# Earlier start of the output projection at the end of the state scan, with its PSUM banks, the routing-table and gating order, and the GpSimd note writes rearranged

A Trainium2 kernel in raw Bass, reviewed for correctness before it was run.

## The reference

~~~python
import numpy as np
import jax
import jax.numpy as jnp
def _softmax(x, axis=-1):
    return jax.nn.softmax(x, axis=axis)
def _gelu(x):
    return jax.nn.gelu(x, approximate=True)
def _silu(x):
    return jax.nn.silu(x)
def _sigmoid(x):
    return jax.nn.sigmoid(x)
def _layernorm(x, axis=-1, eps=1e-05):
    m = jnp.mean(x, axis=axis, keepdims=True)
    v = jnp.var(x, axis=axis, keepdims=True)
    return (x - m) / jnp.sqrt(v + eps)
def _scatter_add(tgt, idx, src, axis=0):
    return tgt.at[idx].add(src)
def _segment_sum(src, seg, n):
    return jax.ops.segment_sum(src, seg, n)
kernel_name = 'mk_adaln_d1_jaxref_r8_ff7227'
def setup_inputs(seed: int=0):
    np.random.seed(seed)
    _w = jnp.asarray
    def _L0_attn_setup():
        import jax, jax.numpy as jnp
        import numpy as np
        B_, L_, DM, DIN, DXB, DS, DC, DTR = (2, 512, 256, 512, 128, 16, 4, 128)
        key = jax.random.key(seed)
        ks = jax.random.split(key, 12)
        s = lambda k, shape, sc=0.02: jax.random.normal(k, shape, jnp.float32) * sc
        dt = jnp.exp(jax.random.uniform(ks[9], (DIN,), jnp.float32) * (np.log(0.1) - np.log(0.001)) + np.log(0.001))
        bdt = dt + jnp.log(-jnp.expm1(-dt))
        A_log = jnp.log(jnp.tile(jnp.arange(1, DS + 1, dtype=jnp.float32), (DIN, 1)))
        return {'hidden_states': jax.random.normal(ks[0], (B_, L_, DM), jnp.float32), 'Wx': s(ks[1], (DXB, DM)), 'bx': jnp.zeros((DXB,), jnp.float32), 'Wz': s(ks[2], (DIN, DM)), 'bz': jnp.zeros((DIN,), jnp.float32), 'conv_w': s(ks[3], (DIN, 1, DC), 0.2), 'conv_b': jnp.zeros((DIN,), jnp.float32), 'WB': s(ks[4], (DXB, DM)), 'WC': s(ks[5], (DIN, DM)), 'Wdt_down': s(ks[6], (DTR, DM)), 'Wdt': s(ks[7], (DIN, DTR), DTR ** (-0.5)), 'bdt': bdt, 'A_log': A_log, 'D': jnp.ones((DIN,), jnp.float32), 'Wout': s(ks[8], (DM, DIN)), 'bout': jnp.zeros((DM,), jnp.float32)}
    _L0_attn_in = _L0_attn_setup()
    def _L0_ffn_setup():
        import jax, jax.numpy as jnp
        import numpy as np
        NUM_EXPERTS = 8
        TOP_K = 2
        EMB = 256
        MLP = 512
        B, S = (4, 128)
        key = jax.random.key(seed)
        ks = jax.random.split(key, 5)
        scale_x = 1.0
        return {'x': jax.random.normal(ks[0], (B, S, EMB), dtype=jnp.float32), 'gate_kernel': jax.random.normal(ks[1], (EMB, NUM_EXPERTS), dtype=jnp.float32) / np.sqrt(EMB), 'w0_kernel': jax.random.normal(ks[2], (NUM_EXPERTS, EMB, MLP), dtype=jnp.float32) / np.sqrt(EMB), 'w1_kernel': jax.random.normal(ks[3], (NUM_EXPERTS, EMB, MLP), dtype=jnp.float32) / np.sqrt(EMB), 'wo_kernel': jax.random.normal(ks[4], (NUM_EXPERTS, MLP, EMB), dtype=jnp.float32) / np.sqrt(MLP)}
    _L0_ffn_in = _L0_ffn_setup()
    _L0_c = _w((lambda *s: np.random.randn(*s).astype(np.float32) * 0.05)(2, 256))
    _L0_wmod = _w((lambda *s: np.random.randn(*s).astype(np.float32) * 0.05)(256, 6 * 256) * 256 ** (-0.5))
    _d = {'L0_attn_hidden_states': _L0_attn_in['hidden_states'], 'L0_attn_Wx': _L0_attn_in['Wx'], 'L0_attn_bx': _L0_attn_in['bx'], 'L0_attn_Wz': _L0_attn_in['Wz'], 'L0_attn_bz': _L0_attn_in['bz'], 'L0_attn_conv_w': _L0_attn_in['conv_w'], 'L0_attn_conv_b': _L0_attn_in['conv_b'], 'L0_attn_WB': _L0_attn_in['WB'], 'L0_attn_WC': _L0_attn_in['WC'], 'L0_attn_Wdt_down': _L0_attn_in['Wdt_down'], 'L0_attn_Wdt': _L0_attn_in['Wdt'], 'L0_attn_bdt': _L0_attn_in['bdt'], 'L0_attn_A_log': _L0_attn_in['A_log'], 'L0_attn_D': _L0_attn_in['D'], 'L0_attn_Wout': _L0_attn_in['Wout'], 'L0_attn_bout': _L0_attn_in['bout'], 'L0_ffn_gate_kernel': _L0_ffn_in['gate_kernel'], 'L0_ffn_w0_kernel': _L0_ffn_in['w0_kernel'], 'L0_ffn_w1_kernel': _L0_ffn_in['w1_kernel'], 'L0_ffn_wo_kernel': _L0_ffn_in['wo_kernel'], 'L0_c': _L0_c, 'L0_wmod': _L0_wmod}
    _x0 = _d['L0_attn_hidden_states']
    _d['L0_attn_hidden_states'] = jax.random.normal(jax.random.fold_in(jax.random.key(seed), 1), (2, 1024, 256), dtype=_x0.dtype)
    del _x0
    return _d
def reference(L0_attn_hidden_states, L0_attn_Wx, L0_attn_bx, L0_attn_Wz, L0_attn_bz, L0_attn_conv_w, L0_attn_conv_b, L0_attn_WB, L0_attn_WC, L0_attn_Wdt_down, L0_attn_Wdt, L0_attn_bdt, L0_attn_A_log, L0_attn_D, L0_attn_Wout, L0_attn_bout, L0_ffn_gate_kernel, L0_ffn_w0_kernel, L0_ffn_w1_kernel, L0_ffn_wo_kernel, L0_c, L0_wmod):
    def _L0_attn_ref(hidden_states, Wx, bx, Wz, bz, conv_w, conv_b, WB, WC, Wdt_down, Wdt, bdt, A_log, D, Wout, bout):
        import jax, jax.numpy as jnp
        import numpy as np
        B_, L_, DM, DIN, DXB, DS, DC, DTR = (2, 512, 256, 512, 128, 16, 4, 128)
        b, l, dm = hidden_states.shape
        din, ds = A_log.shape
        dxb = Wx.shape[0]
        nBh = dxb // ds
        nCh = din // ds
        ng = nCh // nBh
        ch = din // nCh
        x = hidden_states @ Wx.T + bx
        z = hidden_states @ Wz.T + bz
        A = -jnp.exp(A_log)
        Bm = (hidden_states @ WB.T).reshape(b, l, nBh, ds)
        Bm = jnp.repeat(Bm, ng, axis=2)
        Cm = (hidden_states @ WC.T).reshape(b, l, nCh, ds)
        dt_lin = hidden_states @ Wdt_down.T @ Wdt.T + bdt
        delta = jax.nn.softplus(dt_lin + bdt)
        x = jnp.repeat(x.reshape(b, l, nBh, ds), ng, axis=2).reshape(b, l, din)
        xc = x.transpose(0, 2, 1)
        xc = jax.lax.conv_general_dilated(xc, conv_w, (1,), [(DC - 1, 0)], dimension_numbers=('NCH', 'OIH', 'NCH'), feature_group_count=din)
        u = jax.nn.silu(xc + conv_b[None, :, None]).transpose(0, 2, 1)
        u_t = u.transpose(1, 0, 2)
        d_t = delta.transpose(1, 0, 2)
        B_t = Bm.transpose(1, 0, 2, 3)
        C_t = Cm.transpose(1, 0, 2, 3)
        def step(h, inp):
            ut, dt_, bt, ct = inp
            dA = jnp.exp(dt_[..., None] * A)
            dBu = ((dt_ * ut).reshape(b, nCh, ch, 1) * bt[:, :, None, :]).reshape(b, din, ds)
            h = dA * h + dBu
            y = (h.reshape(b, nCh, ch, ds) * ct[:, :, None, :]).sum(-1).reshape(b, din)
            return (h, y)
        h0 = jnp.zeros((b, din, ds), hidden_states.dtype)
        _, ys = jax.lax.scan(step, h0, (u_t, d_t, B_t, C_t))
        y = ys.transpose(1, 0, 2)
        y = (y + u * D) * jax.nn.silu(z)
        return y @ Wout.T + bout
    def _L0_ffn_ref(x, gate_kernel, w0_kernel, w1_kernel, wo_kernel):
        import jax, jax.numpy as jnp
        import numpy as np
        NUM_EXPERTS = 8
        TOP_K = 2
        EMB = 256
        MLP = 512
        B, S = (4, 128)
        gate_logits = jnp.einsum('bsd,de->bse', x, gate_kernel)
        top_k_weights, top_k_indices = jax.lax.top_k(gate_logits, TOP_K)
        top_k_weights = jax.nn.softmax(top_k_weights.astype(jnp.float32), axis=-1).astype(x.dtype)
        one_hot = jax.nn.one_hot(top_k_indices, NUM_EXPERTS, dtype=x.dtype)
        combine = jnp.einsum('bsk,bske->bse', top_k_weights, one_hot)
        h0 = jnp.einsum('bsd,edm->bsem', x, w0_kernel)
        h1 = jnp.einsum('bsd,edm->bsem', x, w1_kernel)
        inter = jax.nn.silu(h0) * h1
        out = jnp.einsum('bse,bsem,emd->bsd', combine, inter, wo_kernel)
        return out
    x = L0_attn_hidden_states
    mod = (_silu(L0_c) @ L0_wmod).reshape(L0_c.shape[0], 6, 1, -1)
    sa, ca, ga, sb, cb, gb = (mod[:, 0], mod[:, 1], mod[:, 2], mod[:, 3], mod[:, 4], mod[:, 5])
    ga = (2 * (ga >= 0) - 1) * jnp.maximum(jnp.abs(ga), 0.25)
    gb = (2 * (gb >= 0) - 1) * jnp.maximum(jnp.abs(gb), 0.25)
    h = _layernorm(x, axis=-1) * (1 + ca) + sa
    x = x + ga * _L0_attn_ref(h, L0_attn_Wx, L0_attn_bx, L0_attn_Wz, L0_attn_bz, L0_attn_conv_w, L0_attn_conv_b, L0_attn_WB, L0_attn_WC, L0_attn_Wdt_down, L0_attn_Wdt, L0_attn_bdt, L0_attn_A_log, L0_attn_D, L0_attn_Wout, L0_attn_bout)
    h = _layernorm(x, axis=-1) * (1 + cb) + sb
    x = x + gb * _L0_ffn_ref(h, L0_ffn_gate_kernel, L0_ffn_w0_kernel, L0_ffn_w1_kernel, L0_ffn_wo_kernel)
    return x
_drawn_inputs = setup_inputs
def setup_inputs(seed=0):
    import zlib
    import numpy as np
    out = dict(_drawn_inputs(seed))
    spreads = {'L0_attn_bx': (0.0, 0.8),
     'L0_attn_bz': (0.0, 0.8),
     'L0_attn_conv_b': (0.0, 0.8),
     'L0_attn_D': (1.0, 0.6),
     'L0_attn_bout': (0.0, 2.0)}
    factors = {'L0_attn_Wx': 8.0,
     'L0_attn_Wz': 8.0,
     'L0_attn_conv_w': 8.0,
     'L0_attn_WB': 8.0,
     'L0_attn_WC': 8.0,
     'L0_attn_Wdt_down': 8.0,
     'L0_attn_Wdt': 8.0,
     'L0_attn_bdt': 8.0,
     'L0_attn_A_log': 8.0,
     'L0_attn_Wout': 8.0,
     'L0_ffn_gate_kernel': 8.0,
     'L0_ffn_w0_kernel': 8.0,
     'L0_ffn_w1_kernel': 8.0,
     'L0_ffn_wo_kernel': 8.0}
    for name, (base, spread) in spreads.items():
        noise = np.random.default_rng([zlib.crc32(name.encode()), seed]).standard_normal(out[name].shape)
        drawn = base * np.exp(spread * noise) if base else spread * noise
        out[name] = jnp.asarray(drawn.astype(out[name].dtype))
    for name, factor in factors.items():
        out[name] = (out[name] * factor).astype(out[name].dtype)
    return out
~~~

## The kernel before

This version passed the check below.

Parts that the change does not touch are left out, as marked.

~~~python
import itertools
from contextlib import ExitStack
import numpy as np
import concourse.bass as bass
from concourse import mybir
F32 = mybir.dt.float32
BF16 = mybir.dt.bfloat16
U32 = mybir.dt.uint32
I32 = mybir.dt.int32
ALU = mybir.AluOpType
ACT = mybir.ActivationFunctionType
AX = mybir.AxisListType
P = 128
NB = 2
L = 1024
DM = 256
DIN = 512
DXB = 128
DS = 16
DC = 4
NE = 8
MLP = 512
T = NB * L
NT = T // P
NTB = L // P
KD = DM // P
CH = DIN // P
HF = 512
BLK = P // DS
NG = NB * CH
GS = NG * DS
HC = P // DS
HB = P // (DIN // DXB) // DS
PARTS = 3
KM = MLP // P
LAG = 4
RC = 4
HR = 4
PR = 2
SHARED = (2, 6, 10, 14)
OWN = DS - len(SHARED)
NS = (2 * T - NE) // P + NE
EPS = 1e-5
XW = DM + 5
BX, CB, BDT, DD, BZ, CW, AL = 0, CH, 2 * CH, 3 * CH, 4 * CH, 5 * CH, 5 * CH + CH * DC
NCOL = AL + DIN // BLK
CI8, CIS, CYW, CTRI = P, P + NE, P + NE + NS, P + NE + NS + 2 * P - BLK
SPAIRS = (NS - 3) // 2
RT = T + P
XR = NE * RT + 8 * P
NQ = 4
TQ = NT // NQ
NX = NS - NE
assert NS % 2 and NS - T * 2 // P <= 8
def adaln_mamba_moe(nc, x, cols, rows, consts, sels, cT, wmod, wx, wz, wB, wC, wdd, wdt, wout, gate, w0, w1, wo, out):
    ctx = ExitStack()
    with ctx:
        def sb(name, shape, dt=F32):
            return ctx.enter_context(nc.sbuf_tensor(name, shape, dt))
        def sem(name):
            return ctx.enter_context(nc.semaphore(name))
        xs_dram = nc.dram_tensor("expert_in_scratch", (XR, XW), F32, kind="Internal").ap()
        rows_dram = nc.dram_tensor("mod_rows_scratch", (NB, 4 * DM), F32, kind="Internal").ap()
        B_dram = nc.dram_tensor("B_parts_scratch", (NG, PARTS, 32, L), BF16, kind="Internal").ap()
        A_dram = nc.dram_tensor("A_scratch", (DIN, DS), F32, kind="Internal").ap()
        C_dram = nc.dram_tensor("C_scratch", (NB * DIN, L), F32, kind="Internal").ap()
        du_dram = nc.dram_tensor("du_scratch", (NG, P, L), F32, kind="Internal").ap()
        PS = ctx.enter_context(nc.psum_tensor("PS", [P, 8, HF], F32))
# ... lines 69 to 106 left out
        Y = sb("Y", [P, NB * CH * L])
        POOL = 2 * NE * KD * MLP + NT * XW
# ... lines 109 to 172 left out
        ohp = take(2 * NT * NE).rearrange("p (q i t n) -> p q i t n", q=NQ, i=2, t=TQ)
        ohs = take(NT * NE, BF16).rearrange("p (t n) -> p t n", t=NT)
        sums = take(NQ * NE, BF16).rearrange("p (q n) -> p q n", q=NQ)
        gsum = take(NQ * NE).rearrange("p (q n) -> p q n", q=NQ)
# ... lines 177 to 179 left out
        e_rows = take(NE)
        place = take(NT * NE).rearrange("p (t n) -> p t n", t=NT)
        posf = take(2 * NT).rearrange("p (q i t) -> p q i t", q=NQ, i=2)
        cnt = take(NE)
        cnti = take(NE, I32)
# ... lines 185 to 190 left out
        wo_sb = Y[:, :].rearrange("p (e k n) -> p e k n", e=NE, k=KM)
        take = carve(uT[:, :, :].rearrange("p c n -> p (c n)"), NB * CH * L)
        xg = take(2 * XW).rearrange("p (r n) -> p r n", r=2)
        xgT = take(2 * KD * P).rearrange("p (r k n) -> p r k n", r=2, k=KD)
# ... lines 195 to 216 left out
        c_over, passed = sem("c_over"), sem("passed")
        sel_done, stk_free = sem("sel_done"), sem("stk_free")
        stk_in, crep_in = [sem("stk_in0"), sem("stk_in1")], [sem(f"crep_in{h}") for h in range(RC)]
        brep_mm, exp_done, dbu_done, ud_done = sem("brep_mm"), sem("exp_done"), sem("dbu_done"), sem("ud_done")
        spread_in, shared_done = sem("spread_in"), sem("shared_done")
        scan_done, prod_done, ysum_done, yev_done = sem("scan_done"), sem("prod_done"), sem("ysum_done"), sem("yev_done")
        d_done, zero_rows, xs_zeroed, z_mm, sz_done = (sem(n) for n in ("d_done", "zero_rows", "xs_zeroed", "z_mm", "sz_done"))
        folded, gated, bout_done = (sem(n) for n in ("folded", "gated", "bout_done"))
        regated = sem("regated")
        o_mm, x2_step, stat2_done, aggr2_done, rstd2_done, centred = (
            sem(n) for n in ("o_mm", "x2_step", "stat2_done", "aggr2_done", "rstd2_done", "centred"))
        h2_rows, h2_mm, h2_done, g_mm = (sem(n) for n in ("h2_rows", "h2_mm", "h2_done", "g_mm"))
        route_step, gap_done, ex_done, max_done, index_done, picked, rank_mm, rank_read, count_mm = (
            sem(n) for n in ("route_step", "gap_done", "ex_done", "max_done", "index_done", "picked", "rank_mm", "rank_read", "count_mm"))
        w01_in, wo_in, sent, xg_in = sem("w01_in"), sem("wo_in"), [sem(f"sent{q}") for q in range(NQ)], [sem("xg_in0"), sem("xg_in1")]
        xT_mm, xT_done, h0_mm, h01_mm, sil_done, inter_done = (sem(n) for n in ("xT_mm", "xT_done", "h0_mm", "h01_mm", "sil_done", "inter_done"))
        iT_mm, iT_done, oe_mm, yo_done = (sem(n) for n in ("iT_mm", "iT_done", "oe_mm", "yo_done"))
        x2_out, noted, meta_done, gsel_done, yo_free, added = (sem(n) for n in ("x2_out", "noted", "meta_done", "gsel_done", "yo_free", "added"))
        col_in = sem("col_in")
        ident_by_in, wdt_in, wz_in, placed_w = (sem(n) for n in ("ident_by_in", "wdt_in", "wz_in", "placed_w"))
        placed, tails_known, ready_known, arrived = sem("placed"), sem("tails_known"), sem("ready_known"), sem("arrived")
        def by_place(rows):
            return rows.rearrange("(h b) n -> b h n", h=HC)
        def owned_to(k):
            return k - shared_to(k)
        def shared_to(k):
            return sum(j < k for j in SHARED)
        def pair(bank):
            return PS[:, bank:bank + 2, :].rearrange("p a n -> p (a n)")
        x_dram = x.rearrange("(t p) n -> p t n", p=P)
        out_dram = out.rearrange("(t p) n -> p t n", p=P)
        block = ctx.enter_context(nc.Block())
        @block.sync
        def _(sp):
            wmod_rows = wmod.rearrange("(k p) n -> p k n", p=P)
            def x_rows(q):
                sp.dma_start(x_tok[:, 4 * q:4 * q + 4, :], x_dram[:, 4 * q:4 * q + 4, :]).then_inc(x_in[q], 16)
            sp.dma_start(wmod_sb[:, :, 0:2 * DM], wmod_rows[:, :, 0:2 * DM]).then_inc(wmod_col_in, 16)
            x_rows(0)
            x_rows(1)
            sp.dma_start(wmod_sb[:, :, 2 * DM:6 * DM], wmod_rows[:, :, 2 * DM:6 * DM]).then_inc(wmod_row_in, 16)
            x_rows(2)
            x_rows(3)
# ... lines 260 to 265 left out
            for c in range(CH):
                sp.dma_start(wout_sb[:, c, :], by_place(wout[P * c:P * c + P, :])).then_inc(w_in, 16)
            sp.wait_ge(acol_turned, 1)
            sp.dma_start(A_dram.rearrange("(n k) s -> n (k s)", k=BLK), aturn).then_inc(acol_out, 16)
# ... lines 270 to 324 left out
            def w0_of(e):
                sp.wait_ge(exp_done, DS * (e + 1))
                sp.dma_start(w0_sb[:, e], w0[e].rearrange("(k p) n -> p k n", p=P)).then_inc(w01_in, 16)
            def C_of(g2, last):
                for r in range(2):
                    for k in range(DS):
                        sp.wait_ge(prod_done, g2 * (2 * DS) + (r * DS + k + 1))
                        sp.dma_start(crep[:, k % RC, :],
                                     C_dram.rearrange("(h s) n -> h s n", s=DS)[bass.ds((g2 * 2 + r) * HC, HC), k, :]
                                     .unsqueeze(0).broadcast_to([DS, HC, L])).then_inc(crep_in[k % RC], 16)
                        if last and k in (3, 7, 11):
                            w0_of(3 * r + k // 4)
# ... lines 337 to 339 left out
                        if k == DS // 2 + 2 and not (last and r == 1):
                            sp.wait_ge(scan_done, g2 * (2 * DS) + (r * DS + 2))
                            du_of(g2 + r, 1 - r)
            sp.wait_ge(z_mm, 1)
# ... lines 344 to 350 left out
            C_of(NG // 2 - 1, True)
            sp.wait_ge(ysum_done, RC + NG * DS)
            w0_of(NG - 2)
            w0_of(NG - 1)
# ... lines 355 to 363 left out
            def rows_in(first, r):
                sp.dma_start(xg[:, r, :], xs_dram[bass.ds(first, P), :]).then_inc(xg_in[r], 16)
            sp.wait_ge(o_mm, NT)
            sp.wait_ge(ready_known, 1)
            sp.sem_inc(arrived, 1)
# ... lines 369 to 393 left out
        def _(pe):
# ... lines 395 to 496 left out
            pe.wait_ge(C_copied, 1 + NB * CH)
            pe.sem_inc(dbu_done, 1)
            pe.sem_inc(yev_done, 1)
            def front(g2, r, k):
                n = g2 * (2 * DS) + (r * DS + k + 1)
                if k == 0:
                    pe.wait_ge(stk_in[r], g2 * 16 + 16)
                if k - 1 in SHARED:
                    pe.wait_ge(spread_in, g2 * (2 * len(SHARED)) + (r * len(SHARED) + shared_to(k)))
                else:
                    pe.wait_ge(dbu_done, g2 * (2 * OWN) + (r * OWN + owned_to(k) + 1))
                for half in range(2):
                    m = pe.matmul(PS[:, 4 + half, :], sel[0:PARTS * 32, k, :], stk[0:PARTS * 32, r, HF * half:HF * half + HF],
                                  start=True, stop=True)
                m.then_inc(brep_mm, 1)
                if k == DS - 1:
                    pe.wait_ge(brep_mm, n)
                    pe.sem_inc(stk_free, 1)
            def back(g2, r, k):
                if k == 0:
                    pe.wait_ge(yev_done, g2 * 2 + (r + 1))
                    pe.wait_ge(ud_done, g2 * 2 + (r + 1))
                    for half in range(2):
                        pe.matmul(PS[:, 6 + half, :], ident[:, :],
                                  uT[:, bass.ds(g2 * 2 + r, 1), HF * half:HF * half + HF].rearrange("p c n -> p (c n)"),
                                  start=True, stop=False)
                pe.wait_ge(prod_done, g2 * (2 * DS) + (r * DS + k + 1 + RC))
                for half in range(2):
                    m = pe.matmul(PS[:, 6 + half, :], ident[:, :], prod[:, k % PR, HF * half:HF * half + HF],
                                  start=False, stop=k == DS - 1)
                m.then_inc(ysum_done, 1)
            def outward_y(t):
                b, at = t // NTB, t % NTB * P
                if t == 0:
                    pe.wait_ge(folded, 2)
                    pe.wait_ge(gated, CH)
                if t in (0, 2):
                    pe.wait_ge(scan_done, 2 + NG * DS - (t == 0))
                if t == NTB:
                    pe.wait_ge(gated, CH * NB)
                if t >= 4:
                    pe.wait_ge(x2_step, t - 3)
                for k in range(CH):
                    m = pe.matmul(PS[:, t % 4, 0:DM], uT[:, b * CH + k, at:at + P], (wout0, wout_sb)[b][:, k, :],
                                  start=k == 0, stop=k == CH - 1)
                m.then_inc(o_mm, 1)
            def blocks_of(g2, last):
                for r in range(2):
                    for k in range(DS):
                        if k + LAG < DS:
                            front(g2, r, k + LAG)
                        elif r == 0 or not last:
                            front(g2 + r, 1 - r, k + LAG - DS)
                        if last and r == 1 and k == DS - 2:
                            outward_y(0)
                            outward_y(1)
                        elif last and r == 1 and k == DS - 1:
                            outward_y(2)
                        back(g2, r, k)
            for k in range(LAG):
                front(0, 0, k)
            with pe.Fori(0, NG // 2 - 1) as g2:
                blocks_of(g2, False)
            blocks_of(NG // 2 - 1, True)
            def turn_h2(t):
                pe.wait_ge(h2_rows, t + 1)
                if t >= 2:
                    pe.wait_ge(h2_done, t - 1)
                for k in range(KD):
                    m = pe.transpose(PS[:, 4 + t % 2, P * k:P * k + P], h2row[:, t, P * k:P * k + P], ident[:, :])
                m.then_inc(h2_mm, 1)
            def logits(t):
                q, i = t // TQ, t % TQ
                pe.wait_ge(h2_done, t + 1)
                if q >= 2 and i == 0:
                    pe.wait_ge(rank_read, q - 1)
                for k in range(KD):
                    m = pe.matmul(PS[:, 6 + q % 2, NE * i:NE * i + NE], h2s[:, t % 2, k, :], gate_sb[:, k, :],
                                  start=k == 0, stop=k == KD - 1)
                m.then_inc(g_mm, 1)
            def ranks(q):
                pe.wait_ge(picked, q + 1)
                for i in range(TQ + (q >= NQ - 2)):
                    to = PS[:, 6 + q % 2, P + NE * i:P + NE * i + NE]
                    parts = [(ones, ohs[:, TQ * q + j, :]) for j in range(i)]
                    if q:
                        parts.append((ones, sums[:, q, :]))
                    if i < TQ:
                        parts.append((tri, ohs[:, TQ * q + i, :]))
                    for n, (w, rhs) in enumerate(parts):
                        m = pe.matmul(to, w, rhs, start=n == 0, stop=n == len(parts) - 1)
                m.then_inc(rank_mm, 1)
            for t in range(TQ - 1, 2 * TQ):
                outward_y(t)
            for q in range(NQ):
                first = TQ * q
                turn_h2(first)
                for t in range(first + 1, first + TQ):
                    turn_h2(t)
                    logits(t - 1)
                logits(first + TQ - 1)
                if q < NQ - 2:
                    outward_y(first + 2 * TQ)
                ranks(q)
                if q < NQ - 2:
                    for t in range(first + 2 * TQ + 1, first + 3 * TQ):
                        outward_y(t)
            def turn(s2, r):
                pe.wait_ge(xg_in[r], s2 * 16 + 16)
                pe.wait_ge(xT_done, s2 * 2 + (r + 1))
                for k in range(KD):
                    m = pe.transpose(PS[:, 0, P * k:P * k + P], xg[:, r, P * k:P * k + P], ident[:, :])
                m.then_inc(xT_mm, 1)
            def expert_of(s2, r):
                return pe.value_load(etab[0:1, bass.ds(s2 * 2 + r, 1)], min_val=0, max_val=NE - 1)
            def hidden(s2, r, e=None):
                if e is None:
# ... lines 614 to 627 left out
            def outward(s2, r):
# ... lines 629 to 634 left out
                m.then_inc(oe_mm, 1)
            pe.wait_ge(x2_step, NT)
            pe.wait_ge(w01_in, 16 * 2 * NE)
            pe.wait_ge(wo_in, 16 * NE)
# ... lines 639 to 662 left out
        def _(act):
# ... lines 664 to 674 left out
            act.dma_start(iota8[:, :], consts[:, CI8:CI8 + NE]).then_inc(small_in, 16)
            act.dma_start(iota_s[:, :], consts[:, CIS:CIS + NS]).then_inc(small_in, 16)
            for c in range(CH):
                act.dma_start(bx_rows[HB * DS * c:HB * DS * c + HB * DS, :],
# ... lines 679 to 766 left out
            def decays(g2, r, k):
                n = r * DS + k
                act.wait_ge(scan_done, g2 * (2 * DS) + (n + 1))
                act.activation(pair(2 * (k % 2)).unsqueeze(1),
                               delta[:, bass.ds(g2 * 2 + r, 1), :], ACT.Exp,
                               scale=decay[:, bass.ds(g2 * (2 * DS) + n, 1)]).then_inc(exp_done, 1)
            def spread_B(g2, r, k):
                act.wait_ge(brep_mm, g2 * (2 * DS) + (r * DS + k + 1))
                act.activation(spread[:, :], pair(4), ACT.Copy).then_inc(spread_in, 1)
            def leave(g2, r):
                act.wait_ge(ysum_done, g2 * (2 * DS) + ((r + 1) * DS + RC))
                act.sem_inc(passed, 1)
                act.activation(uT[:, bass.ds(g2 * 2 + r, 1), :], pair(6).unsqueeze(1),
# ... lines 780 to 831 left out
        def _(dve):
# ... lines 833 to 842 left out
            def normal_x(b):
                dve.wait_ge(rstd_done, b * 2 + 2)
                for j in range(2):
                    if b:
                        dve.wait_ge(turned, (b - 1) * 2 + (j + 1))
                    for t in range(4):
                        at = b * NTB + (4 * j + t)
                        dve.tensor_scalar(xn[:, j, t, :], x_tok[:, at, :], mv[:, at, 0:1],
                                          rstd[:, at:at + 1], ALU.subtract, ALU.mult).then_inc(xn_done, 1)
            measured_x(0)
            dve.wait_ge(heads_done, 1)
# ... lines 854 to 885 left out
            dve.wait_ge(small_in, 16 * 3)
            dve.tensor_reduce(since[:, :], tri_f[:, :], AX.X, ALU.add).then_inc(zero_rows, 1)
            dve.wait_ge(zero_rows, 2)
            dve.tensor_scalar(zrow[:, DM:DM + 1], since[:, :], float(1 - P), None, ALU.add).then_inc(zero_rows, 1)
            dve.wait_ge(zero_rows, 3)
            dve.tensor_scalar(since[:, :], since[:, :], float(T + 1 - P), None, ALU.add).then_inc(zero_rows, 1)
            for b in range(NB):
                dve.tensor_copy(Dcol[:, CH * b:CH * b + CH], col[:, DD:DD + CH]).then_inc(d_done, 1)
# ... lines 894 to 945 left out
            ga = [grow[:, b, 0, :].unsqueeze(1) for b in range(NB)]
            dve.tensor_tensor(wout0[:, :, :], wout_sb[:, :, :], ga[0].broadcast_to([P, CH, DM]), ALU.mult).then_inc(folded, 1)
            dve.wait_ge(folded, 1)
            dve.tensor_tensor(wout_sb[:, :, :], wout_sb[:, :, :], ga[1].broadcast_to([P, CH, DM]), ALU.mult).then_inc(folded, 1)
            dve.wait_ge(folded, 2)
            for b in range(NB):
                mine = x_tok[:, NTB * b:NTB * b + NTB, :]
                dve.tensor_tensor(grow[:, b, 0, :], grow[:, b, 0, :], row, ALU.mult).then_inc(bout_done, 1)
                dve.wait_ge(bout_done, 2 * b + 1)
                dve.tensor_tensor(mine, mine, ga[b].broadcast_to([P, NTB, DM]), ALU.add).then_inc(bout_done, 1)
            def drive(g2, r, k):
                n = r * DS + k
                if k == 0:
                    dve.wait_ge(du_in[r], g2 * 16 + 16)
                dve.wait_ge(brep_mm, g2 * (2 * DS) + (n + 1))
                dve.wait_ge(scan_done, g2 * (2 * DS) + (n + 1))
                dve.tensor_tensor(dbu[:, owned_to(k) % 2, :], pair(4), du[:, r, :], ALU.mult).then_inc(dbu_done, 1)
            def scan(g2, r, k):
                n = r * DS + k
                dve.wait_ge(exp_done, g2 * (2 * DS) + (n + 1))
                if k in SHARED:
                    driven = spread[:, :]
                    dve.wait_ge(shared_done, g2 * (2 * len(SHARED)) + (r * len(SHARED) + shared_to(k) + 1))
                else:
                    driven = dbu[:, owned_to(k) % 2, :]
                    dve.wait_ge(dbu_done, g2 * (2 * OWN) + (r * OWN + owned_to(k) + 2))
                dve.wait_ge(prod_done, g2 * (2 * DS) + (n + RC - HR + 1))
                dve.tensor_tensor_scan(hst[:, k % HR, :], pair(2 * (k % 2)), driven, 0.0,
                                       ALU.mult, ALU.add).then_inc(scan_done, 1)
            def driven_of(g2, last):
                for r in range(2):
                    for k in range(1, DS):
                        if k not in SHARED:
                            drive(g2, r, k)
                        scan(g2, r, k - 1)
                    if r == 0 or not last:
                        drive(g2 + r, 1 - r, 0)
                    scan(g2, r, DS - 1)
            drive(0, 0, 0)
            with dve.Fori(0, NG // 2 - 1) as g2:
                driven_of(g2, False)
            driven_of(NG // 2 - 1, True)
            route = [0]
            def step(ins):
                ins.then_inc(route_step, 1)
                route[0] += 1
            def settled():
                dve.wait_ge(route_step, route[0])
            def route_tables():
                dve.wait_ge(ysum_done, RC + NG * DS)
                step(dve.tensor_copy(tri, tri_f[:, :]))
                step(dve.memset(ones, 1.0))
                step(dve.memset(onef, 1.0))
                step(dve.tensor_scalar(e_rows, iota8[:, :], float(RT), None, ALU.mult))
                step(dve.tensor_copy(ef[:, 0:NE], iota8[:, :]))
                step(dve.tensor_copy(etab[:, 0:NE], iota8[:, :]))
                settled()
                step(dve.tensor_scalar(own_row, e_rows, since[:, :], float(T), ALU.subtract, ALU.add))
            def added_y(t):
                dve.wait_ge(o_mm, t + 1)
                dve.tensor_tensor(x_tok[:, t, :], PS[:, t % 4, 0:DM], x_tok[:, t, :], ALU.add).then_inc(x2_step, 1)
            def measured(t):
                dve.wait_ge(x2_step, t + 1)
                dve.bn_stats(stat[:, t, :], x_tok[:, t, :]).then_inc(stat2_done, 1)
            def gathered(t):
                dve.wait_ge(stat2_done, t + 1)
                dve.bn_aggr(mv[:, t, :], stat[:, t, :]).then_inc(aggr2_done, 1)
            def centre(t):
                if t >= TQ:
                    dve.wait_ge(h2_rows, t - TQ + 1)
                dve.wait_ge(aggr2_done, t + 1)
                dve.scalar_tensor_tensor(x2n[:, t % TQ, :], x_tok[:, t, :], mv[:, t, 0:1], grow[:, t // NTB, 2, :],
                                         ALU.subtract, ALU.mult).then_inc(centred, 1)
            def h2_of(t):
                dve.wait_ge(centred, t + 1)
                dve.wait_ge(rstd2_done, 2 * (t // TQ) + 2)
                dve.scalar_tensor_tensor(h2row[:, t, 0:DM], x2n[:, t % TQ, :], rstd[:, t:t + 1], grow[:, t // NTB, 3, :],
                                         ALU.mult, ALU.add).then_inc(h2_rows, 1)
            def pick(q):
# ... lines 1025 to 1043 left out
                if q < NQ - 1:
                    step(dve.tensor_reduce(gsum[:, q, :], ohs[:, tiles, :].rearrange("p t n -> p n t"), AX.X, ALU.add))
                    settled()
                    if q:
                        step(dve.tensor_tensor(sums[:, q + 1, :], sums[:, q, :], gsum[:, q, :], ALU.add))
                    else:
                        step(dve.tensor_copy(sums[:, q + 1, :], gsum[:, q, :]))
            def weights(q):
                tiles = slice(TQ * q, TQ * q + TQ)
                dve.wait_ge(ex_done, q + 1)
                step(dve.tensor_scalar(w12[:, 2, tiles], w12[:, 1, tiles], 1.0, None, ALU.add))
                step(dve.tensor_copy(h2row[:, tiles, DM + 2], idx2[:, q, 0, :]))
                settled()
                step(dve.reciprocal(w12[:, 2, tiles], w12[:, 2, tiles]))
                settled()
                step(dve.tensor_tensor(h2row[:, tiles, DM + 4], w12[:, 1, tiles], w12[:, 2, tiles], ALU.mult))
                settled()
                step(dve.tensor_tensor(h2row[:, tiles, DM + 3], w12[:, 2, tiles], h2row[:, tiles, DM + 4], ALU.subtract))
            def place_of(q):
                tiles = slice(TQ * q, TQ * q + TQ)
# ... lines 1064 to 1074 left out
                dve.sem_inc(placed, 1)
                if q == NQ - 2:
                    step(dve.tensor_scalar(late, PS[:, 6 + q % 2, P + TQ * NE:P + TQ * NE + NE], float(P), 1.0,
                                           ALU.is_lt, ALU.add))
                    settled()
                    dve.tensor_copy(ready[:, :], late).then_inc(ready_known, 1)
            def gate_y(c):
                dve.wait_ge(yev_done, 1 + c + 1)
                dve.tensor_tensor(uT[:, c, :], uT[:, c, :], szT[:, c, :], ALU.mult).then_inc(gated, 1)
            def residual(q):
                first = TQ * q
                added_y(first)
                for t in range(first + 1, first + TQ):
                    added_y(t)
                    measured(t - 1)
                measured(first + TQ - 1)
                for t in range(first, first + TQ):
                    gathered(t)
            def normal_h2(q):
                for t in range(TQ * q, TQ * q + TQ):
                    centre(t)
                for t in range(TQ * q, TQ * q + TQ):
                    h2_of(t)
            residual(0)
            gate_y(NG - 1)
            normal_h2(0)
            route_tables()
            for q in range(NQ):
                if q < NQ - 1:
                    residual(q + 1)
                pick(q)
                weights(q)
                place_of(q)
                if q < NQ - 1:
                    normal_h2(q + 1)
            step(dve.tensor_copy(cnt, PS[:, 6 + (NQ - 1) % 2, P + TQ * NE:P + TQ * NE + NE]))
            settled()
            dve.tensor_tensor(tail_row[:, :], cnt, own_row, ALU.add).then_inc(tails_known, 1)
            step(dve.tensor_scalar(cnti, cnt, -1.0, 0.0, ALU.add, ALU.max))
            dve.wait_ge(tails_known, 1)
            settled()
            step(dve.tensor_scalar(cnti, cnti, 7, None, ALU.arith_shift_right))
            settled()
            step(dve.tensor_copy(cnt, cnti))
            settled()
            step(dve.tensor_tensor_scan(off, onef, cnt, 0.0, ALU.mult, ALU.add))
            step(dve.tensor_scalar(fall, cnt, float(-P), float(RT), ALU.mult, ALU.add))
            settled()
            step(dve.tensor_tensor(reach, iota_s[:, 0:NX].unsqueeze(1).broadcast_to([P, NE, NX]),
                                   off.unsqueeze(2).broadcast_to([P, NE, NX]), ALU.is_ge))
            settled()
            step(dve.tensor_reduce(ef[:, NE:NS], reach.rearrange("p j s -> p s j"), AX.X, ALU.add))
            settled()
            step(dve.tensor_scalar(etab[:, NE:NS], ef[:, NE:NS], float(NE - 1), None, ALU.min))
            step(dve.tensor_tensor(reach, reach, fall.unsqueeze(2).broadcast_to([P, NE, NX]), ALU.mult))
            settled()
            step(dve.tensor_reduce(rf, reach.rearrange("p j s -> p s j"), AX.X, ALU.add))
            settled()
            step(dve.scalar_tensor_tensor(rf, iota_s[:, 1:NX + 1], float(P), rf, ALU.mult, ALU.add))
            settled()
            step(dve.tensor_copy(rtab[:, NE:NS], rf))
# ... lines 1136 to 1145 left out
            def noted_of(s2, r):
# ... lines 1147 to 1150 left out
                dve.tensor_copy(btab[:, slot], xg[:, r, DM + 1:DM + 2]).then_inc(meta_done, 1)
                dve.tensor_scalar(ptab[:, slot], xg[:, r, DM:DM + 1], -1.0, float(T), ALU.mult, ALU.add).then_inc(meta_done, 1)
                dve.wait_ge(meta_done, s2 * 8 + (4 * r + 1))
                dve.tensor_tensor(wtab[:, slot], wsel[:, slot], xg[:, r, DM + 4:DM + 5], ALU.add).then_inc(meta_done, 1)
# ... lines 1155 to 1189 left out
        def _(gp):
            gp.memset(nhalf[:, :], -0.5).then_inc(nhalf_done, 1)
            gp.wait_ge(nhalf_done, 1)
            for b in range(NB):
                half = slice(NTB * b, NTB * b + NTB)
                gp.wait_ge(aggr_done, NTB * b + NTB)
                gp.tensor_scalar(rstd[:, half], mv[:, half, 1], EPS, None, ALU.add).then_inc(rstd_done, 1)
                gp.wait_ge(rstd_done, 2 * b + 1)
                gp.tensor_tensor(rstd[:, half], rstd[:, half], nhalf[:, half], ALU.pow).then_inc(rstd_done, 1)
            for g in range(NG):
# ... lines 1200 to 1203 left out
                if g >= 2:
                    gp.wait_ge(du_out[g % 2], 16 * (g // 2))
                gp.tensor_tensor(du_st[g % 2], delta[:, g, :], uT[:, g, :], ALU.mult).then_inc(du_made, 1)
            def weigh(g2, r, k):
                n = r * DS + k
                gp.wait_ge(scan_done, g2 * (2 * DS) + (n + 3))
                gp.wait_ge(crep_in[k % RC], g2 * (2 * DS // RC * 16) + (n // RC + 1) * 16)
                gp.wait_ge(ysum_done, g2 * (2 * DS) + (n + RC - PR + 1))
                gp.tensor_tensor(prod[:, k % PR, :], hst[:, k % HR, :], crep[:, k % RC, :], ALU.mult).then_inc(prod_done, 1)
            def gate_y(g2, r):
                chunk = bass.ds(g2 * 2 + r, 1)
                gp.wait_ge(yev_done, g2 * 2 + (r + 2))
                gp.sem_inc(passed, 1)
                gp.tensor_tensor(uT[:, chunk, :], uT[:, chunk, :], szT[:, chunk, :], ALU.mult).then_inc(gated, 1)
            def weighed_of(g2, first):
                for r in range(2):
                    for k in range(DS):
                        if k + 2 in SHARED:
                            share(g2, r, k + 2)
                        weigh(g2, r, k)
                        if k == RC + 2 and not (first and r == 0):
                            gate_y(g2 - (1 - r), 1 - r)
            def share(g2, r, k):
                gp.wait_ge(du_in[r], g2 * 16 + 16)
                gp.wait_ge(spread_in, g2 * (2 * len(SHARED)) + (r * len(SHARED) + shared_to(k) + 1))
                gp.tensor_tensor(spread[:, :], spread[:, :], du[:, r, :], ALU.mult).then_inc(shared_done, 1)
            gp.sem_inc(ysum_done, RC)
            weighed_of(0, True)
            with gp.Fori(1, NG // 2) as g2:
                weighed_of(g2, False)
            gp.wait_ge(ysum_done, RC + NG * DS)
            gp.memset(h2row[:, 0:NTB, DM + 1], 0.0)
            gp.memset(h2row[:, NTB:NT, DM + 1], 1.0).then_inc(noted, 1)
            gp.tensor_scalar(h2row[:, :, DM], iota_s[:, 0:NT], float(-P), since[:, :], ALU.mult, ALU.add).then_inc(noted, 1)
            def rstd_of(q):
                tiles = slice(TQ * q, TQ * q + TQ)
                gp.wait_ge(aggr2_done, TQ * q + TQ)
                gp.tensor_scalar(rstd[:, tiles], mv[:, tiles, 1], EPS, None, ALU.add).then_inc(rstd2_done, 1)
                gp.wait_ge(rstd2_done, 2 * q + 1)
                gp.tensor_tensor(rstd[:, tiles], rstd[:, tiles], nhalf[:, tiles], ALU.pow).then_inc(rstd2_done, 1)
            def send(q, part):
                for t, i in list(itertools.product(range(TQ * q, TQ * q + TQ), range(2)))[part]:
                    gp.indirect_dma_start(out=xs_dram, out_offset=bass.IndirectOffsetOnAxis(ap=posu[:, i, t:t + 1], axis=0),
                                          in_=h2row[:, t, :], in_offset=None).then_inc(sent[q], 16)
            rstd_of(0)
            rstd_of(1)
            gp.wait_ge(noted, 2)
            for q in range(NQ):
                gp.wait_ge(placed, q + 1)
                if q < NQ - 2:
                    send(q, slice(0, 3))
                    rstd_of(q + 2)
                    send(q, slice(3, 2 * TQ))
                else:
                    send(q, slice(0, 2 * TQ))
            gp.wait_ge(tails_known, 1)
            for e in range(NE):
                gp.indirect_dma_start(out=xs_dram, out_offset=bass.IndirectOffsetOnAxis(ap=tail_row[:, e:e + 1], axis=0),
                                      in_=zrow[:, :], in_offset=None).then_inc(sent[NQ - 1], 16)
            gp.wait_ge(sent[NQ - 1], 16 * (2 * TQ + NE))
            gp.sem_inc(arrived, 1)
            gp.wait_ge(x2_out, 16 * 4)
            gp.sem_inc(yo_free, 2)
            for slot in range(NS):
                gp.wait_ge(yo_done, 2 + slot + 1)
                if slot:
                    gp.wait_ge(added, 16 * slot)
# ... lines 1271 to 1275 left out
def kernel(**inputs):
# ... lines 1277 to 1280 left out
    a = {k[3:]: _np.asarray(v) for k, v in inputs.items()}
    at = {k.replace("attn_", ""): v for k, v in a.items()}
    def by_channel(v):
        v = v.reshape(CH, P, -1)
        return v.transpose(1, 0, 2).reshape(P, -1)
    def repeated(v):
        v = v.reshape(DXB // DS, 1, DS, -1)
        return _np.broadcast_to(v, (DXB // DS, DIN // DXB, DS, v.shape[-1])).reshape(DIN, -1)
    cols = _np.concatenate([by_channel(repeated(at["bx"])), by_channel(at["conv_b"]), by_channel(at["bdt"]),
                            by_channel(at["D"]), by_channel(at["bz"]), by_channel(at["conv_w"].reshape(DIN, DC)),
                            at["A_log"].reshape(DIN // BLK, BLK, DS).transpose(2, 1, 0).reshape(P, -1)], axis=1)
    rows = _np.broadcast_to(at["bout"][None], (P, DM))
    consts = _np.zeros((P, CTRI + P), _np.float32)
    consts[:, :P] = _np.eye(P)
# ... lines 1295 to 1303 left out
    arrays = {
        "x": at["hidden_states"].reshape(T, DM), "cols": cols, "rows": rows, "consts": consts, "sels": sels.reshape(96, -1),
        "cT": a["c"].T, "wmod": a["wmod"], "wx": repeated(at["Wx"]).T, "wz": at["Wz"].T, "wB": at["WB"].T, "wC": at["WC"].T,
        "wdd": at["Wdt_down"].T, "wdt": at["Wdt"].T, "wout": at["Wout"].T, "gate": a["ffn_gate_kernel"],
        "w0": a["ffn_w0_kernel"], "w1": a["ffn_w1_kernel"], "wo": a["ffn_wo_kernel"],
    }
    nc = _bacc.Bacc("TRN2", target_bir_lowering=False, num_devices=1)
    args, feeds = [], {}
    for name, v in arrays.items():
        v = _np.ascontiguousarray(v)
        feeds[f"in_{name}"] = v
        args.append(nc.dram_tensor(f"in_{name}", v.shape, _mybir.dt.from_np(v.dtype), kind="ExternalInput").ap())
    args.append(nc.dram_tensor("out", (T, DM), _mybir.dt.float32, kind="ExternalOutput").ap())
# ... lines 1317 to 1320 left out
~~~

## The change

The change overlaps the tail of the Mamba scan with the output projection. Tiles 0 and 1 go to the B-broadcast banks 4 and 5, which fall free before the decay banks do, and tiles 2 to 4, into banks 0 to 2, are slotted one after each of the last three accumulations. On the Vector engine the routing tables and the first normalisation move ahead of the last gating. On GpSimd the first `rstd_of` runs before the wait for the last y sum, so the route phase starts sooner.

~~~diff
--- before.py
+++ after.py
@@ -234,8 +234,10 @@
         x2_out, noted, meta_done, gsel_done, yo_free, added = (sem(n) for n in ("x2_out", "noted", "meta_done", "gsel_done", "yo_free", "added"))
         col_in = sem("col_in")
         ident_by_in, wdt_in, wz_in, placed_w = (sem(n) for n in ("ident_by_in", "wdt_in", "wz_in", "placed_w"))
         placed, tails_known, ready_known, arrived = sem("placed"), sem("tails_known"), sem("ready_known"), sem("arrived")
+        def o_bank(t):
+            return (4, 5)[t] if t < 2 else (t - 2) % 4
         def by_place(rows):
             return rows.rearrange("(h b) n -> b h n", h=HC)
         def owned_to(k):
             return k - shared_to(k)
@@ -529,16 +531,18 @@
                 b, at = t // NTB, t % NTB * P
                 if t == 0:
                     pe.wait_ge(folded, 2)
                     pe.wait_ge(gated, CH)
-                if t in (0, 2):
-                    pe.wait_ge(scan_done, 2 + NG * DS - (t == 0))
+                    pe.wait_ge(dbu_done, 1 + NG * OWN)
+                    pe.wait_ge(spread_in, NG * len(SHARED))
+                if t in (2, 4):
+                    pe.wait_ge(scan_done, 2 + NG * DS - (t == 2))
                 if t == NTB:
                     pe.wait_ge(gated, CH * NB)
-                if t >= 4:
+                if t >= 6:
                     pe.wait_ge(x2_step, t - 3)
                 for k in range(CH):
-                    m = pe.matmul(PS[:, t % 4, 0:DM], uT[:, b * CH + k, at:at + P], (wout0, wout_sb)[b][:, k, :],
+                    m = pe.matmul(PS[:, o_bank(t), 0:DM], uT[:, b * CH + k, at:at + P], (wout0, wout_sb)[b][:, k, :],
                                   start=k == 0, stop=k == CH - 1)
                 m.then_inc(o_mm, 1)
             def blocks_of(g2, last):
                 for r in range(2):
@@ -546,14 +550,15 @@
                         if k + LAG < DS:
                             front(g2, r, k + LAG)
                         elif r == 0 or not last:
                             front(g2 + r, 1 - r, k + LAG - DS)
-                        if last and r == 1 and k == DS - 2:
+                        ending = last and r == 1 and k >= DS - 3
+                        if ending and k == DS - 3:
                             outward_y(0)
                             outward_y(1)
-                        elif last and r == 1 and k == DS - 1:
-                            outward_y(2)
                         back(g2, r, k)
+                        if ending:
+                            outward_y(k - DS + 5)
             for k in range(LAG):
                 front(0, 0, k)
             with pe.Fori(0, NG // 2 - 1) as g2:
                 blocks_of(g2, False)
@@ -585,9 +590,9 @@
                         parts.append((tri, ohs[:, TQ * q + i, :]))
                     for n, (w, rhs) in enumerate(parts):
                         m = pe.matmul(to, w, rhs, start=n == 0, stop=n == len(parts) - 1)
                 m.then_inc(rank_mm, 1)
-            for t in range(TQ - 1, 2 * TQ):
+            for t in range(5, 2 * TQ):
                 outward_y(t)
             for q in range(NQ):
                 first = TQ * q
                 turn_h2(first)
@@ -991,9 +996,9 @@
                 route[0] += 1
             def settled():
                 dve.wait_ge(route_step, route[0])
             def route_tables():
-                dve.wait_ge(ysum_done, RC + NG * DS)
+                dve.wait_ge(prod_done, RC + NG * DS)
                 step(dve.tensor_copy(tri, tri_f[:, :]))
                 step(dve.memset(ones, 1.0))
                 step(dve.memset(onef, 1.0))
                 step(dve.tensor_scalar(e_rows, iota8[:, :], float(RT), None, ALU.mult))
@@ -1092,14 +1097,16 @@
                     gathered(t)
             def normal_h2(q):
                 for t in range(TQ * q, TQ * q + TQ):
                     centre(t)
+                if q == 0:
+                    dve.wait_ge(ysum_done, RC + NG * DS)
                 for t in range(TQ * q, TQ * q + TQ):
                     h2_of(t)
             residual(0)
+            route_tables()
+            normal_h2(0)
             gate_y(NG - 1)
-            normal_h2(0)
-            route_tables()
             for q in range(NQ):
                 if q < NQ - 1:
                     residual(q + 1)
                 pick(q)
@@ -1230,12 +1237,8 @@
             gp.sem_inc(ysum_done, RC)
             weighed_of(0, True)
             with gp.Fori(1, NG // 2) as g2:
                 weighed_of(g2, False)
-            gp.wait_ge(ysum_done, RC + NG * DS)
-            gp.memset(h2row[:, 0:NTB, DM + 1], 0.0)
-            gp.memset(h2row[:, NTB:NT, DM + 1], 1.0).then_inc(noted, 1)
-            gp.tensor_scalar(h2row[:, :, DM], iota_s[:, 0:NT], float(-P), since[:, :], ALU.mult, ALU.add).then_inc(noted, 1)
             def rstd_of(q):
                 tiles = slice(TQ * q, TQ * q + TQ)
                 gp.wait_ge(aggr2_done, TQ * q + TQ)
                 gp.tensor_scalar(rstd[:, tiles], mv[:, tiles, 1], EPS, None, ALU.add).then_inc(rstd2_done, 1)
@@ -1245,8 +1248,12 @@
                 for t, i in list(itertools.product(range(TQ * q, TQ * q + TQ), range(2)))[part]:
                     gp.indirect_dma_start(out=xs_dram, out_offset=bass.IndirectOffsetOnAxis(ap=posu[:, i, t:t + 1], axis=0),
                                           in_=h2row[:, t, :], in_offset=None).then_inc(sent[q], 16)
             rstd_of(0)
+            gp.wait_ge(ysum_done, RC + NG * DS)
+            gp.memset(h2row[:, 0:NTB, DM + 1], 0.0)
+            gp.memset(h2row[:, NTB:NT, DM + 1], 1.0).then_inc(noted, 1)
+            gp.tensor_scalar(h2row[:, :, DM], iota_s[:, 0:NT], float(-P), since[:, :], ALU.mult, ALU.add).then_inc(noted, 1)
             rstd_of(1)
             gp.wait_ge(noted, 2)
             for q in range(NQ):
                 gp.wait_ge(placed, q + 1)
~~~

## The check

The check is the build for the chip, then a run in the instruction-level simulator with its race detector on. The run must end, and the outputs must be finite and agree with the reference within bounds. The ways it can end:

A. it passes
B. a data race: two accesses to the same memory (SBUF, PSUM or DRAM) that nothing orders, a PSUM bank conflict among them
C. a semaphore race: a wait that different increments can meet, or an increment or clear that is not ordered with a wait and can change what the wait sees
D. deadlock or hang: instructions wait on each other for ever, whether the build finds the cycle, the simulator stops, or the run times out
E. NaN or inf turns up in an output or on the way
F. wrong values: finite, but they differ from the reference by more than the check allows
G. a read of memory that was never written or still holds another tile's data, or an access out of bounds
H. the build refuses the kernel: no space, an operand or instruction that the hardware rules do not allow, or a check of the builder such as low-precision accumulation
I. the chip stops the program with an error

## The review, before the run

**PSUM banks of the projection (least trusted).**
The producer now writes `PS[:, o_bank(t), 0:DM]`, with `(4, 5)[t] if t < 2 else (t - 2) % 4`. Tiles 0 to 7 therefore land in banks 4, 5, 0, 1, 2, 3, 0, 1.

The only consumer is `added_y`, and no hunk touches it: `dve.tensor_tensor(x_tok[:, t, :], PS[:, t % 4, 0:DM], x_tok[:, t, :], ALU.add)`. It reads tiles 0 to 7 from banks 0, 1, 2, 3, 0, 1, 2, 3. The two agree for no t: tiles 0 and 1 differ, and from t = 2 on the reader is two banks off.

Ordering then breaks as well as values:
- `added_y(0)` waits for `o_mm` >= 1 and reads bank 0, columns 0 to 255. Tile 2's matmuls write those same bytes after `scan_done` >= 2 + 128 - 1 = 129, which is scan 14 of the last block. That wait does not cover `added_y(0)`, which follows scan 15. The reader's `o_mm` >= 1 covers only tile 0. Nothing orders the pair.
- `added_y(1)` reads bank 1 against tile 3's write in the same way.
- `added_y(2)` waits for `o_mm` >= 3 and reads bank 2. Tile 4 writes bank 2 after `back` of k = 14 and k = 15, waiting only for `scan_done` >= 130. The Vector engine can read while PE still waits on GpSimd products, and the write then arrives with no edge from the read.
- Tile 6 writes bank 0 after `x2_step` >= 3, while `added_y(4)` also reads bank 0 and comes later than that step.

The PSUM page of the Trainium skill says that a PE write and a Vector read in one bank and quadrant at the same time is a collision. Here even the bytes coincide. Without a detector, tile 0 would add either leftover exp decays or tile 2's result, both finite and wrong.

**Banks 4 and 5, producer side: safe.**
`dbu_done` >= 1 + 8*12 = 97 is the drive of the final k = 15, counting PE's one initial increment. `spread_in` >= 32 is the last shared k = 14. These are the last Vector and Scalar reads of the broadcast. `turn_h2(0)` and `turn_h2(1)` reuse the banks after `h2_rows`, which follows `added_y`.

**Banks 0 to 3 against decays: safe.**
Scan 14 is the last reader of pair 0/1 and scan 15 of pair 2/3. The waits at t = 2 and t = 4 match them. For t >= 6, `x2_step` >= t - 3 releases tile t - 4, the previous user of `(t - 2) % 4`. That would hold if the reader used the same map.

**Deadlock: none found.**
PE waits before `back` of k = 13 for drive 15. That drive needs scan 13, which needs product 9, which needs `back` of k = 7, already issued. Front k = 15 was issued at k = 11. Scan 14 needs product 10 and scan 15 needs product 11, and neither needs `back` of k = 13. Tile counts are right: 0 and 1, then 2, 3, 4 from `k - DS + 5`, then `range(5, 2 * TQ)`.

**Moved gate_y(NG - 1): safe.**
Tile 8 waits for `gated` >= 8 and is issued after `logits(3)`, which needs only `normal_h2(0)`. The gate follows that on the Vector engine, with no cycle.

**route_tables on `prod_done`: plausible.**
132 means every product is made, so `hst` and `crep` are free. `prod` itself is still read by PE. `h2_of` and the GpSimd memsets keep `ysum_done` >= 132. The carve of `tri`, `ones` and `x2n` is not shown, so some risk remains there.

**rstd_of(0) before the notes: safe.**
It needs `aggr2_done` >= 4 only. `noted` still reaches 2 before any send.

**Shapes, dtypes, build.**
Each output is 256 fp32 columns in one bank. Nothing new for the builder to refuse.

The race comes up during the run, before the outputs are compared.

A 2%, B 86%, C 1%, D 1%, E 1%, F 7%, G 1%, H 0.5%, I 0.5%.

Forecast: B

## The result

The version failed with a data race.

~~~text
PsumBankConflict: PSUM bank conflict (core 0): DVE READ(PS) and the earlier PE WRITE(PS) both use PSUM bank 0, partitions 0-31, and nothing orders them: the earlier instruction is PE instruction #705 and engine DVE is only synchronized with PE instructions through #695. Two engines may not access one 2048-byte PSUM bank within the same 32-partition quadrant at the same time, reads included and whether or not their bytes overlap (here partitions 0-127 on PE and 0-127 on DVE): the bank is one single-ported RAM per partition and the hardware does not arbitrate. On trn2 the NEFF runs to completion and NRT reports TRAINIUM_NC_ERROR_TYPE_PSUM_COLLISION (NRT_EXEC_COMPLETED_WITH_ERR, code 1004), a colliding read can return corrupted data and a colliding Activation or DVE write is mostly dropped; measured for every pairing of a PE write, an Activation read or write and a DVE read or write in one block, clean across quadrants and across banks. Order the two with a semaphore wait, or put them on different banks. (neuron-cc's scheduler fences such pairs, in a pass concourse does not run; Tile serializes the accesses to each PSUM bank.)
Prior Instruction I-1655 :  PE Matmult out=[dt.float32@PS_set:[[4096, 128], [1, 256]]] in=[dt.float32@wout0_set+768:[[1024, 128], [1, 256]], dt.float32@uT_set+3328:[[8192, 128], [1, 128]]] start_tensor_calc=False stop_tensor_calc=True tile_size=(128, 128) tile_position=(0, 0)  update:S[o_mm]++1
Current Instruction I-3876 : DVE TensorTensor wait:S[o_mm]>=1 out=[dt.float32@x_tok_set:[[4096, 128], [1, 256]]] in=[dt.float32@PS_set:[[4096, 128], [1, 256]], dt.float32@x_tok_set:[[4096, 128], [1, 256]]] op=AluOpType.add  update:S[x2_step]++1
~~~

## The repair

A later version passed the same check. Against the failing version:

~~~diff
--- before.py
+++ after.py
@@ -1002,19 +1002,19 @@
                 step(dve.memset(ones, 1.0))
                 step(dve.memset(onef, 1.0))
                 step(dve.tensor_scalar(e_rows, iota8[:, :], float(RT), None, ALU.mult))
                 step(dve.tensor_copy(ef[:, 0:NE], iota8[:, :]))
                 step(dve.tensor_copy(etab[:, 0:NE], iota8[:, :]))
                 settled()
                 step(dve.tensor_scalar(own_row, e_rows, since[:, :], float(T), ALU.subtract, ALU.add))
             def added_y(t):
                 dve.wait_ge(o_mm, t + 1)
-                dve.tensor_tensor(x_tok[:, t, :], PS[:, t % 4, 0:DM], x_tok[:, t, :], ALU.add).then_inc(x2_step, 1)
+                dve.tensor_tensor(x_tok[:, t, :], PS[:, o_bank(t), 0:DM], x_tok[:, t, :], ALU.add).then_inc(x2_step, 1)
             def measured(t):
                 dve.wait_ge(x2_step, t + 1)
                 dve.bn_stats(stat[:, t, :], x_tok[:, t, :]).then_inc(stat2_done, 1)
             def gathered(t):
                 dve.wait_ge(stat2_done, t + 1)
                 dve.bn_aggr(mv[:, t, :], stat[:, t, :]).then_inc(aggr2_done, 1)
             def centre(t):
                 if t >= TQ:
                     dve.wait_ge(h2_rows, t - TQ + 1)
~~~

## Why

**The fault.** The change gives the output projection a new bank map, `return (4, 5)[t] if t < 2 else (t - 2) % 4`, and uses it only on the writing side: `m = pe.matmul(PS[:, o_bank(t), 0:DM], ...)`. The only reader of these sums, `added_y`, still says `PS[:, t % 4, 0:DM]`.

Writer banks for tiles 0 to 7 are 4, 5, 0, 1, 2, 3, 0, 1. Reader banks are 0, 1, 2, 3, 0, 1, 2, 3. They agree for no tile. The reader's wait, `dve.wait_ge(o_mm, t + 1)`, covers tile t, but for t up to 13 the bank it then reads belongs to tile t + 2 in the writer's map.

**The message.** The Vector instruction waits for `S[o_mm]>=1` and increments `x2_step`, so it is `added_y(0)`, reading bank 0. The PE instruction can be decoded from its operands:
- `wout0_set+768` is k = 3, since 3 * 256 = 768.
- `uT_set+3328` is 3 * 1024 + 256, which is chunk 3 at `at` = 256, so t = 2.
- The output at offset 0 of `PS_set` is bank 0, which is `o_bank(2)`.

It is therefore the last matmul of tile 2.

The instruction numbers fit. If waits ride on the instructions and take no numbers of their own, PE #695 is the last matmul of tile 0. Four matmuls of tile 1, two of `back` at k = 13 and four of tile 2 then end at #705. `o_mm` >= 1 reaches only as far as #695, as the message says.

Tile 2's own wait, `scan_done` >= 2 + 128 - 1 = 129, orders its write after the last decay read of banks 0 and 1. It does not order it with `added_y(0)`, which the Vector engine issues after the scans. Both access columns 0 to 255 of bank 0 on all 128 partitions, so the bytes themselves overlap, not only the bank.

The `x2_step` waits do not order the later pairs either. Tile t + 2, from t + 2 = 6, waits for `x2_step` >= t - 1, which covers reads only up to tile t - 2. The run stopped before showing any of these later pairs.

**The repair.** One line changes: the reader takes `PS[:, o_bank(t), 0:DM]`. `added_y(0)` now reads bank 4, which tile 0 wrote and `o_mm` >= 1 covers.

Reuse is ordered too. From t = 6 the bank's previous tile is t - 4, and `pe.wait_ge(x2_step, t - 3)` waits for exactly that read. Banks 4 and 5 pass to `turn_h2(0)` and `turn_h2(1)` after `h2_rows`, which follows `added_y` on the Vector engine.

This is a cure and not a silencing. It adds no wait; it makes the existing waits speak of the bank that is read, and it gives each tile its own sum. The repaired version passed the output comparison as well as the race detector.

**What had nothing to do with it.** The moved `gate_y(NG - 1)`, `route_tables` on `prod_done`, the later GpSimd note writes, the new `dbu_done`, `spread_in` and `scan_done` waits, and the tile issue points all stay in the version that passed.

**Not settled.** The values the faulty version would have produced are not run. Bank 0 could have held leftover decays, tile 2's sums, or part of them.

## On a chip

Yes, it would do harm on a chip. By the code, each `added_y(t)` adds a bank that does not hold tile t, so the residual is wrong even if the accesses never coincide in time. By the PSUM page of the Trainium skill, a PE write that does coincide with a Vector read of that bank and quadrant raises `PSUM_COLLISION` (status 1004), and the colliding read can return wrong data.

## The review in hindsight

The forecast was right, and so was the cause. The deciding step was to look for the consumer of the renumbered banks outside the diff, and to write both maps out: banks 4, 5, 0, 1, 2, 3, 0, 1 against 0, 1, 2, 3, 0, 1, 2, 3.

The second step was to ask what the reader's wait covers: "The reader's `o_mm` >= 1 covers only tile 0. Nothing orders the pair." That is the pair in the tool's message, `added_y(0)` against tile 2 in bank 0.

The choice of race over wrong values rested on the detector stopping the run before outputs are compared, and it did. The places called safe (banks 4 and 5 on the producer side, the decays' banks, the moved gate, the rearranged GpSimd notes) are unchanged in the version that passed.

No real flaw shows in the review.

## What to carry to other kernels

When a change renumbers the PSUM banks or slots of a producer, find every reader of that buffer, also outside the diff, and list writer and reader indices side by side for the first trips. A wait on tile t's count covers the writes up to tile t; it does not cover a reader whose map points at a later tile's bank. Check the reuse wait against the same map: with four banks in rotation, it must cover the read of the tile that last held the bank.
